# A change to a kernel

A Trainium2 kernel in raw Bass. Each change is traced through the code before it is run; then its result is given, and at the end why.

## The inputs

From the reference program:

~~~python
kernel_name = 'mk_cond_resid_d1_seqx_r2_73e926'
_drawn_inputs = setup_inputs
def setup_inputs(seed: int=0):
    np.random.seed(seed)
    _w = jnp.asarray
    def _rec_inputs():
        import jax
        import jax.numpy as jnp
        _rk = jax.random.key(seed)
        x = 0.0001044 + 1 * jax.random.normal(jax.random.fold_in(_rk, 1), (16, 512, 512), jnp.float32)
        _lenS = 512 - jax.random.randint(jax.random.fold_in(_rk, 7), (16,), 0, max(1, 512 // 4) + 1, jnp.int32)
        _lenS2 = 512 - jax.random.randint(jax.random.fold_in(_rk, 8), (16,), 0, max(1, 512 // 4) + 1, jnp.int32)
        cond_1024 = 0.00141218 + 0.997886 * jax.random.normal(jax.random.fold_in(_rk, 11), (16, 512), jnp.float32)
        return (x, cond_1024)
    x, cond_1024 = _rec_inputs()
    def _L0_cond_setup():
        import jax, jax.numpy as jnp
        import numpy as np
        B, T, C = (64, 256, 512)
        key = jax.random.key(seed)
        ks = jax.random.split(key, 17)
        s_in = 1.0 / np.sqrt(C)
        def lin(kw, kb, fan_in):
            s = 1.0 / np.sqrt(fan_in)
            W = jax.random.uniform(kw, (C, fan_in), jnp.float32, -s, s)
            b = jax.random.uniform(kb, (C,), jnp.float32, -s, s)
            return (W, b)
        Wxz, bxz = lin(ks[0], ks[1], C)
        Whz, bhz = lin(ks[2], ks[3], C)
        Wxr, bxr = lin(ks[4], ks[5], C)
        Whr, bhr = lin(ks[6], ks[7], C)
        Wxh, bxh = lin(ks[8], ks[9], C)
        Whh, bhh = lin(ks[10], ks[11], C)
        Whq, bhq = lin(ks[12], ks[13], C)
        X = jax.random.normal(ks[14], (B, T, C), jnp.float32)
        h0 = jax.random.normal(ks[15], (B, C), jnp.float32)
        return {'X': X, 'h0': h0, 'Wxz': Wxz, 'bxz': bxz, 'Whz': Whz, 'bhz': bhz, 'Wxr': Wxr, 'bxr': bxr, 'Whr': Whr, 'bhr': bhr, 'Wxh': Wxh, 'bxh': bxh, 'Whh': Whh, 'bhh': bhh, 'Whq': Whq, 'bhq': bhq}
    _L0_cond_all = _L0_cond_setup()
    _L0_cond_in = {k: v for k, v in _L0_cond_all.items() if k in ('Wxz', 'bxz', 'Whz', 'bhz', 'Wxr', 'bxr', 'Whr', 'bhr', 'Wxh', 'bxh', 'Whh', 'bhh', 'Whq', 'bhq')}
    del _L0_cond_all
    return {'x': x, 'cond_1024': cond_1024, 'L0_cond_Wxz': _L0_cond_in['Wxz'], 'L0_cond_bxz': _L0_cond_in['bxz'], 'L0_cond_Whz': _L0_cond_in['Whz'], 'L0_cond_bhz': _L0_cond_in['bhz'], 'L0_cond_Wxr': _L0_cond_in['Wxr'], 'L0_cond_bxr': _L0_cond_in['bxr'], 'L0_cond_Whr': _L0_cond_in['Whr'], 'L0_cond_bhr': _L0_cond_in['bhr'], 'L0_cond_Wxh': _L0_cond_in['Wxh'], 'L0_cond_bxh': _L0_cond_in['bxh'], 'L0_cond_Whh': _L0_cond_in['Whh'], 'L0_cond_bhh': _L0_cond_in['bhh'], 'L0_cond_Whq': _L0_cond_in['Whq'], 'L0_cond_bhq': _L0_cond_in['bhq']}
def setup_inputs(seed=0):
    import zlib
    import numpy as np
    out = dict(_drawn_inputs(seed))
    spreads = {}
    factors = {'cond_1024': 3.353,
     'L0_cond_bxz': 22.801,
     'L0_cond_Whz': 4.098,
     'L0_cond_bhz': 24.378,
     'L0_cond_Wxr': 8.0,
     'L0_cond_bxr': 200.0,
     'L0_cond_Whr': 8.0,
     'L0_cond_bhr': 200.0,
     'L0_cond_bxh': 4.701,
     'L0_cond_bhh': 4.614}
    for name, (base, spread) in spreads.items():
        noise = np.random.default_rng([zlib.crc32(name.encode()), seed]).standard_normal(out[name].shape)
        drawn = base * np.exp(spread * noise) if base else spread * noise
        out[name] = jnp.asarray(drawn.astype(out[name].dtype))
    for name, factor in factors.items():
        out[name] = (out[name] * factor).astype(out[name].dtype)
    return out
~~~

## The kernel

This version passes the check below. Lines that stand in the diff are not repeated here, as marked.

~~~python
from contextlib import ExitStack
# ... lines 2 to 36 stand in the diff
        z_gate = sb("z_gate", [P, G, B])
        z_not = sb("z_not", [P, G, B])
# ... lines 39 to 59 stand in the diff
        pre_done = [sem("r_pre_done"), sem("z_pre_done"), sem("h_pre_done")]
        r_turned = [sem(f"r_turned{h}") for h in range(N)]
        z_turned = sem("z_turned")
        h_turned = [sem(f"h_turned{h}") for h in range(N)]
        r_ready = [sem(f"r_ready{h}") for h in range(N)]
        z_ready = sem("z_ready")
        cand_ready = [sem(f"cand_ready{h}") for h in range(N)]
        reset_ready = [sem(f"reset_ready{h}") for h in range(N)]
        fresh_ready = [sem(f"fresh_ready{h}") for h in range(N)]
        state_ready = [sem(f"state_ready{h}") for h in range(N)]
# ... lines 70 to 140 stand in the diff
                            pe.wait_ge(state_ready[h], t + 1)
                        if m == a and g == H:
                            pe.wait_ge(reset_ready[h], t + 1)
# ... lines 144 to 273 stand in the diff
    import concourse.bacc as _bacc
    from concourse import mybir as _mybir
# ... lines 276 to 312 stand in the diff
~~~

## The check

Each version is built for the chip and then run in the instruction-level simulator with its race detector on. The run must end, and the outputs must be finite and agree with the reference within bounds. A version can fail by a data race, a semaphore race, a deadlock, NaN or inf, wrong values, a read of memory that it has not written, or a refusal by the build. The simulator fills memory that was never written with NaN and refuses most reads of bytes that still belong to an earlier tile.

## Change 1, to the kernel above

~~~diff
--- before.py
+++ after.py
@@ -2,35 +2,73 @@
 import concourse.bass as bass
 from concourse import mybir
 F32 = mybir.dt.float32
+F32R = mybir.dt.float32r
 ALU = mybir.AluOpType
 ACT = mybir.ActivationFunctionType
 P = 128
 G = 4
 Q = 32
 B = 16
-PAIRS = 8
-TS = 2 * PAIRS
 C = G * P
+HI, LO = range(2)
 R, Z, H = range(3)
+GATES = 3 * G
+UNITS = [(HI, w, m) for m in range(G) for w in (HI, LO)] + [(LO, HI, m) for m in range(G)]
+U = len(UNITS)
 PARTS = [(0, 1), (1, 2), (2, 4)]
 N = len(PARTS)
+TS = 32
+YS = P // B
+Y_PLACES = (6, 7)
+X_PLACES = tuple(s for s in range(YS) if s not in Y_PLACES)
+PIECES = 2 * G
+WQ_STEP = 4
 def gru(nc, x_t, x_res, h0, w_x, w_h, w_q, b_gate, b_out, out):
-    tiles = x_t.shape[0]
-    pairs = tiles * PAIRS
+    blocks = x_res.shape[0]
+    steps = blocks * YS
+    pairs = steps // 2
+    tiles = [(0, TS // 2)] + [(s, TS) for s in range(TS // 2, steps - TS // 2, TS)] + [(steps - TS // 2, TS // 2)]
+    last_tile = len(tiles) - 1
+    def tile_of(t):
+        return (t + TS // 2) // TS
+    def x_work(t):
+        n = tile_of(t)
+        start, size = tiles[n]
+        s = t - start
+        if n == last_tile:
+            return []
+        if n == 0:
+            return [(1, s - 2, 0, U)] if 2 <= s < 2 + GATES else []
+        if s % YS in Y_PLACES:
+            return []
+        u = ((s // YS) * len(X_PLACES) + s % YS) * (U // 2)
+        return [(n + 1, u // U, u % U, u % U + U // 2)]
+    def x_done(t):
+        return [(d, k) for d, k, _, end in x_work(t) if end == U]
+    def y_work(t):
+        u, s = t // YS - 1, t % YS
+        if u < 0 or s not in Y_PLACES:
+            return []
+        a = Y_PLACES.index(s) * (U // 2)
+        return [(u, a, a + U // 2)]
     with ExitStack() as ctx:
-        def sb(name, shape):
-            return ctx.enter_context(nc.sbuf_tensor(name, shape, F32))
+        def sb(name, shape, dt=F32):
+            return ctx.enter_context(nc.sbuf_tensor(name, shape, dt))
+        def bank(name):
+            return ctx.enter_context(nc.psum_tensor(name, [P, 512], F32))
         def sem(name):
             return ctx.enter_context(nc.semaphore(name))
-        wx = [sb(f"wx{g}", [P, G, C]) for g in range(3)]
+        w_part = [[sb(f"w_part{g}{a}", [P, G, C], F32R) for a in (HI, LO)] for g in range(4)]
         wh = [sb(f"wh{g}", [P, G, C]) for g in range(3)]
-        wq = sb("wq", [P, G, C])
-        bias_in = sb("bias_in", [P, 2, 3, P])
-        bias_rows = sb("bias_rows", [P, 3, P])
-        bias_out = sb("bias_out", [P, P])
-        xt = sb("xt", [P, 2, PAIRS, G, Q])
-        y_io = sb("y_io", [P, 2, PAIRS, P])
+        bias_in = sb("bias_in", [P, 2, GATES])
+        bias_gate = sb("bias_gate", [P, GATES])
+        bias_out = sb("bias_out", [P, C])
+        x_part = [[sb(f"x_part{n}{a}", [P, G, TS * B], F32R) for a in (HI, LO)] for n in range(2)]
+        x_raw = sb("x_raw", [P, G, TS * B // 2])
+        x_gate = sb("x_gate", [P, 2, 3, G, TS * B])
+        y_io = sb("y_io", [P, 2, C])
         states = sb("states", [P, 2, G, 3 * B])
+        s_part = [sb(f"s_part{a}", [P, 2, G, P], F32R) for a in (HI, LO)]
         reset_state = sb("reset_state", [P, G, 2 * B])
         pre_t = [sb(f"pre_t{g}", [P, G, Q]) for g in range(3)]
         r_gate = sb("r_gate", [P, G, B])
@@ -39,21 +77,30 @@
         cand = sb("cand", [P, G, B])
         kept = sb("kept", [P, G, B])
         fresh = sb("fresh", [P, G, B])
-        pre = [ctx.enter_context(nc.psum_tensor(f"pre{a}", [P, 3, 512], F32)) for a in range(2)]
-        y_bank = [ctx.enter_context(nc.psum_tensor(f"y_bank{a}", [P, 512], F32)) for a in range(2)]
+        rh_bank = [bank(f"rh_bank{a}") for a in range(2)]
+        z_bank = [bank(f"z_bank{a}") for a in range(2)]
+        x_bank = [bank(f"x_bank{a}") for a in range(2)]
+        y_bank = [bank(f"y_bank{a}") for a in range(2)]
         zeroed = sem("zeroed")
-        wx_loaded = [sem(f"wx_loaded{g}") for g in range(3)]
+        wx_loaded = [sem(f"wx_loaded{g}") for g in range(4)]
         wh_loaded = [sem(f"wh_loaded{g}") for g in range(3)]
-        wq_loaded = sem("wq_loaded")
-        bias_loaded = sem("bias_loaded")
+        w_hi_ready = sem("w_hi_ready")
+        w_lo_ready = sem("w_lo_ready")
+        bias_gate_loaded = sem("bias_gate_loaded")
+        bias_out_loaded = sem("bias_out_loaded")
         bias_ready = sem("bias_ready")
         h0_loaded = sem("h0_loaded")
         banks_primed = sem("banks_primed")
-        pre_filled = sem("pre_filled")
-        y_filled = sem("y_filled")
-        xt_loaded = [sem("xt_loaded0"), sem("xt_loaded1")]
-        xt_used = sem("xt_used")
-        y_loaded = [sem("y_loaded0"), sem("y_loaded1")]
+        x_loaded = sem("x_loaded")
+        x_hi_ready = sem("x_hi_ready")
+        x_lo_ready = sem("x_lo_ready")
+        x_projected = sem("x_projected")
+        x_copied = sem("x_copied")
+        x_put = [sem(f"x_put_{g}") for g in "rzh"]
+        residual_loaded = [sem("residual_loaded0"), sem("residual_loaded1")]
+        residual_ready = sem("residual_ready")
+        s_hi_ready = sem("s_hi_ready")
+        s_lo_ready = sem("s_lo_ready")
         y_projected = sem("y_projected")
         y_added = sem("y_added")
         stored = [sem("stored0"), sem("stored1")]
@@ -70,71 +117,136 @@
         block = ctx.enter_context(nc.Block())
         def flat(t):
             return t.rearrange("p m b -> p (m b)")
-        def state_of(k, s):
-            return states[:, (k + 1) % 2, :, 2 * B:3 * B] if s == 0 else states[:, k % 2, :, B:2 * B]
+        def gate_bank(g, par):
+            return z_bank[par][:, 0:P] if g == Z else rh_bank[par][:, (0 if g == R else P):(P if g == R else 2 * P)]
+        def state_before(t):
+            par = t // 2 % 2
+            return states[:, 1 - par, :, 2 * B:3 * B] if t % 2 == 0 else states[:, par, :, B:2 * B]
+        def state_after(t):
+            return state_before(t + 1)
+        def s_cols(t):
+            return slice(t % YS * B, (t % YS + 1) * B)
+        def w_raw(g):
+            return x_gate[:, 1, H if g == 3 else g]
+        def x_piece(d, c):
+            half, m = divmod(c, G)
+            cols = tiles[d][1] * B // 2
+            return m, slice(half * cols, (half + 1) * cols)
+        def raw_piece(d, c):
+            m, cols = x_piece(d, c)
+            if d < 2:
+                return (x_raw if d == 0 else x_gate[:, 1, Z])[:, m, cols]
+            return x_raw[:, m, 0:cols.stop - cols.start]
+        def split_work(t):
+            n = tile_of(t)
+            start, size = tiles[n]
+            s = t - start
+            pieces = [(1, s * G + c) for c in range(G)] if n == 0 and s < 2 else []
+            if n + 2 <= last_tile and s % (size // 2) >= size // 2 - G:
+                pieces.append((n + 2, s // (size // 2) * G + s % (size // 2) - (size // 2 - G)))
+            return pieces
         @block.sync
         def _(sp):
-            def load_xt(n):
-                sp.dma_start(xt[:, n % 2], x_t[n]).then_inc(xt_loaded[n % 2], 16)
-            def load_res(n):
-                sp.dma_start(y_io[:, n % 2], x_res[n]).then_inc(y_loaded[n % 2], 16)
-            load_xt(0)
-            sp.dma_start(wx[R][:], w_x[R]).then_inc(wx_loaded[R], 16)
-            for j in range(G):
-                rows = slice(Q * j, Q * (j + 1))
-                sp.dma_start(bias_in[rows].rearrange("p a g c -> p (a g c)"),
-                             b_gate[j:j + 1].to_broadcast([Q, 6 * P])).then_inc(bias_loaded, 16)
-                sp.dma_start(bias_out[rows], b_out[j:j + 1].to_broadcast([Q, P])).then_inc(bias_loaded, 16)
-            sp.dma_start(wx[Z][:], w_x[Z]).then_inc(wx_loaded[Z], 16)
-            sp.dma_start(wx[H][:], w_x[H]).then_inc(wx_loaded[H], 16)
-            sp.wait_ge(zeroed, 2)
-            sp.dma_start(states[:, 1, :, 2 * B:3 * B], h0).then_inc(h0_loaded, 16)
+            def load_x(to, start, count):
+                sp.dma_start(to[:, :, 0:count * B], x_t[:, :, start * B:(start + count) * B]).then_inc(x_loaded, 16)
+            def load_half_x(d, half):
+                start, size = tiles[d]
+                sp.wait_ge(x_lo_ready, d * PIECES + half * G if (d, half) != (2, 0) else PIECES)
+                load_x(x_raw, start + half * size // 2, size // 2)
+            def load_residual(u):
+                sp.dma_start(y_io[:, u % 2], x_res[u]).then_inc(residual_loaded[u % 2], 16)
+            def load_wx(g):
+                sp.dma_start(w_raw(g), w_q if g == 3 else w_x[g]).then_inc(wx_loaded[g], 16)
+            def store(u):
+                sp.wait_ge(y_added, 2 * (u + 1))
+                sp.dma_start(out[u], y_io[:, u % 2]).then_inc(stored[u % 2], 16)
+            load_x(x_raw, *tiles[0])
+            load_wx(R)
+            sp.dma_start(bias_in[:], b_gate).then_inc(bias_gate_loaded, 16)
+            load_wx(Z)
+            load_wx(H)
             for g in range(3):
                 sp.dma_start(wh[g][:], w_h[g]).then_inc(wh_loaded[g], 16)
-            sp.dma_start(wq[:], w_q).then_inc(wq_loaded, 16)
-            load_res(0)
-            load_xt(1)
-            load_res(1)
-            for n in range(tiles):
-                if n + 2 < tiles:
-                    sp.wait_ge(xt_used, n + 1)
-                    load_xt(n + 2)
-                sp.wait_ge(y_added, PAIRS * (n + 1))
-                sp.dma_start(out[n], y_io[:, n % 2]).then_inc(stored[n % 2], 16)
-                if n + 2 < tiles:
-                    sp.wait_ge(stored[n % 2], 16 * (n // 2 + 1))
-                    load_res(n + 2)
-            for n in range(2):
-                sp.wait_ge(stored[n], 16 * (tiles // 2))
+                if g == R:
+                    sp.wait_ge(zeroed, 2)
+                    sp.dma_start(states[:, 1, :, 2 * B:3 * B], h0).then_inc(h0_loaded, 16)
+            sp.wait_ge(w_lo_ready, 2 * G)
+            load_x(x_gate[:, 1, Z], *tiles[1])
+            sp.wait_ge(w_lo_ready, 3 * G)
+            load_wx(3)
+            sp.dma_start(bias_out[:], b_out.to_broadcast([P, C])).then_inc(bias_out_loaded, 16)
+            for u in range(2):
+                load_residual(u)
+            for u in range(blocks):
+                n = tile_of(u * YS)
+                place = u - tiles[n][0] // YS
+                if n + 2 <= last_tile and place * YS in (0, tiles[n][1] // 2):
+                    load_half_x(n + 2, place > 0)
+                if u >= 2:
+                    store(u - 2)
+                    sp.wait_ge(stored[u % 2], (u // 2) * 16)
+                    load_residual(u)
+            for u in (blocks - 2, blocks - 1):
+                store(u)
+            for half in range(2):
+                sp.wait_ge(stored[half], blocks // 2 * 16)
         @block.gpsimd
         def _(pool):
+            def take_x_lo(d, c):
+                m, cols = x_piece(d, c)
+                pool.wait_ge(x_hi_ready, d * PIECES + c + 1)
+                nc.gpsimd.tensor_tensor(x_part[d % 2][LO][:, m, cols], raw_piece(d, c),
+                                        x_part[d % 2][HI][:, m, cols].bitcast(F32), ALU.subtract
+                                        ).then_inc(x_lo_ready, 1)
+            def add_bias(u):
+                pool.wait_ge(residual_loaded[u % 2], (u // 2 + 1) * 16)
+                nc.gpsimd.tensor_tensor(y_io[:, u % 2], y_io[:, u % 2], bias_out[:], ALU.add
+                                        ).then_inc(residual_ready, 1)
             nc.gpsimd.memset(states[:], 0.0).then_inc(zeroed, 1)
             nc.gpsimd.memset(reset_state[:], 0.0).then_inc(zeroed, 1)
+            pool.wait_ge(bias_out_loaded, 16)
+            for t in range(steps):
+                n = tile_of(t)
+                s = t - tiles[n][0]
+                for d, c in split_work(t):
+                    take_x_lo(d, c)
+                if t % YS == 0 and t >= YS:
+                    add_bias(t // YS - 1)
+                pool.wait_ge(s_hi_ready, t + 1)
+                nc.gpsimd.tensor_tensor(s_part[LO][:, t // YS % 2, :, s_cols(t)], state_after(t),
+                                        s_part[HI][:, t // YS % 2, :, s_cols(t)].bitcast(F32), ALU.subtract
+                                        ).then_inc(s_lo_ready, 1)
+            add_bias(blocks - 1)
         @block.tensor
         def _(pe):
-            def project_x(k, g, first, end):
-                n, tp = divmod(k, PAIRS)
-                for m in range(first, end):
-                    for j in range(G):
-                        mm = nc.tensor.matmul(pre[k % 2][Q * j:Q * (j + 1), g, 0:P], xt[:, n % 2, tp, m, :],
-                                              wx[g][:, m, P * j:P * (j + 1)], start=False, stop=(m == G - 1),
-                                              skip_group_check=True)
-                if tp == PAIRS - 1 and g == H and end == G:
-                    mm.then_inc(xt_used, 1)
-            def project_y(k):
-                if k == 0:
-                    pe.wait_ge(wq_loaded, 16)
-                pe.wait_ge(y_filled, k + 1)
-                for m in range(G):
-                    for j in range(G):
-                        mm = nc.tensor.matmul(y_bank[k % 2][Q * j:Q * (j + 1), 0:P], states[:, k % 2, m, B:3 * B],
-                                              wq[:, m, P * j:P * (j + 1)], start=False, stop=(m == G - 1),
-                                              skip_group_check=True)
-                mm.then_inc(y_projected, 1)
-            def recur(g, k, s):
-                t = 2 * k + s
+            def project_x(d, k, first, end):
+                g, m_out = divmod(k, G)
+                cols = tiles[d][1] * B
+                if first == 0 and d * GATES + k >= 2:
+                    pe.wait_ge(x_copied, d * GATES + k - 1)
+                for u in range(first, end):
+                    a, w, m = UNITS[u]
+                    mm = nc.tensor.matmul(x_bank[k % 2][:, 0:cols], w_part[g][w][:, m, P * m_out:P * (m_out + 1)],
+                                          x_part[d % 2][a][:, m, 0:cols], start=(u == 0), stop=(u == U - 1))
+                if end == U:
+                    mm.then_inc(x_projected, 1)
+            def project_y(u, first, end):
+                if first == 0:
+                    pe.wait_ge(s_lo_ready, (u + 1) * YS)
+                    if u >= 2:
+                        pe.wait_ge(y_added, 2 * (u - 1))
+                for k in range(first, end):
+                    a, w, m = UNITS[k]
+                    mm = nc.tensor.matmul(y_bank[u % 2][:], s_part[a][:, u % 2, m, :], w_part[3][w][:, m, :],
+                                          start=(k == 0), stop=(k == U - 1))
+                if end == U:
+                    mm.then_inc(y_projected, 1)
+            def recur(g, t):
+                par, s = t // 2 % 2, t % 2
                 if t == 0:
                     pe.wait_ge(wh_loaded[g], 16)
+                if s == 0:
+                    pe.wait_ge(x_put[g], t // 2 + 1)
                 for m in range(G):
                     for h, (a, _) in enumerate(PARTS):
                         if m == a and g == R:
@@ -144,130 +256,176 @@
                     if g == H:
                         of = reset_state[:, m, B:2 * B] if s == 0 else reset_state[:, m, :]
                     else:
-                        of = states[:, (k + 1) % 2, m, 2 * B:3 * B] if s == 0 else states[:, k % 2, m, 0:2 * B]
+                        of = states[:, 1 - par, m, 2 * B:3 * B] if s == 0 else states[:, par, m, 0:2 * B]
                     rows = B if s == 0 else 2 * B
                     for j in range(G):
-                        mm = nc.tensor.matmul(pre[k % 2][Q * j:Q * j + rows, g, 0:P], of,
+                        mm = nc.tensor.matmul(gate_bank(g, par)[Q * j:Q * j + rows], of,
                                               wh[g][:, m, P * j:P * (j + 1)], start=False, stop=(m == G - 1),
                                               skip_group_check=True)
                 mm.then_inc(pre_done[g], 1)
             pe.wait_ge(zeroed, 2)
-            for a in range(2):
-                for j in range(G):
-                    for g in range(3):
-                        nc.tensor.matmul(pre[a][Q * j:Q * (j + 1), g, 0:P], reset_state[:, 0, :],
-                                         flat(reset_state[:]), start=True, stop=True)
-                    mm = nc.tensor.matmul(y_bank[a][Q * j:Q * (j + 1), 0:P], reset_state[:, 0, :],
-                                          flat(reset_state[:]), start=True, stop=True)
+            for par in range(2):
+                for g in range(3):
+                    for j in range(G):
+                        mm = nc.tensor.matmul(gate_bank(g, par)[Q * j:Q * (j + 1)], reset_state[:, 0, :],
+                                              flat(reset_state[:]), start=(g != H), stop=True,
+                                              skip_group_check=(g == H))
             mm.then_inc(banks_primed, 1)
-            pe.wait_ge(xt_loaded[0], 16)
-            pe.wait_ge(pre_filled, 1)
+            pe.wait_ge(x_lo_ready, PIECES)
             for g in range(3):
-                pe.wait_ge(wx_loaded[g], 16)
-                project_x(0, g, 0, G)
-            for k in range(pairs):
-                more = k + 1 < pairs
-                n, tp = divmod(k + 1, PAIRS)
-                recur(R, k, 0)
-                recur(Z, k, 0)
-                if more:
-                    if tp == 0:
-                        pe.wait_ge(xt_loaded[n % 2], 16 * (n // 2 + 1))
-                    pe.wait_ge(pre_filled, k + 2)
-                    project_x(k + 1, R, 0, 1)
-                recur(H, k, 0)
-                if k > 0:
-                    project_y(k - 1)
-                if more:
-                    project_x(k + 1, R, 1, G)
-                recur(R, k, 1)
-                recur(Z, k, 1)
-                if more:
-                    project_x(k + 1, Z, 0, 1)
-                recur(H, k, 1)
-                if more:
-                    project_x(k + 1, Z, 1, G)
-                    project_x(k + 1, H, 0, G)
-            for h in range(N):
-                pe.wait_ge(state_ready[h], 2 * pairs + 1)
-            project_y(pairs - 1)
+                pe.wait_ge(w_lo_ready, (g + 1) * G)
+                for m_out in range(G):
+                    project_x(0, g * G + m_out, 0, U)
+            for t in range(steps):
+                recur(R, t)
+                recur(Z, t)
+                recur(H, t)
+                for d, k, first, end in x_work(t):
+                    if k == 0 and first == 0:
+                        pe.wait_ge(x_lo_ready, (d + 1) * PIECES)
+                    project_x(d, k, first, end)
+                for u, first, end in y_work(t):
+                    if u == 0 and first == 0:
+                        pe.wait_ge(w_lo_ready, 4 * G)
+                    project_y(u, first, end)
+            project_y(blocks - 1, 0, U)
         @block.scalar
         def _(act):
-            def fill_pre(k):
-                nc.scalar.copy(pre[k % 2][:, :, 0:P], bias_rows[:]).then_inc(pre_filled, 1)
-            def fill_y(k):
-                if k >= 2:
-                    act.wait_ge(y_added, k - 1)
-                nc.scalar.copy(y_bank[k % 2][:, 0:P], bias_out[:]).then_inc(y_filled, 1)
+            def take_w_hi(g, m):
+                if m == 0:
+                    act.wait_ge(wx_loaded[g], 16)
+                nc.scalar.copy(w_part[g][HI][:, m], w_raw(g)[:, m]).then_inc(w_hi_ready, 1)
+            def take_x_hi(d, c):
+                m, cols = x_piece(d, c)
+                if c % G == 0:
+                    act.wait_ge(x_loaded, (d + 1 if d < 2 else 2 * d - 1 + c // G) * 16)
+                nc.scalar.copy(x_part[d % 2][HI][:, m, cols], raw_piece(d, c)).then_inc(x_hi_ready, 1)
+            def copy_x_gate(d, k):
+                g, m_out = divmod(k, G)
+                cols = tiles[d][1] * B
+                act.wait_ge(x_projected, d * GATES + k + 1)
+                if (d, k) == (1, H * G):
+                    act.wait_ge(w_lo_ready, 4 * G)
+                if d >= 2 and k == 0:
+                    act.wait_ge(x_put[H], tiles[d - 1][0] // 2)
+                nc.scalar.activation(x_gate[:, d % 2, g, m_out, 0:cols], x_bank[k % 2][:, 0:cols], ACT.Identity,
+                                     bias=bias_gate[:, k:k + 1]).then_inc(x_copied, 1)
+            for c in range(PIECES):
+                take_x_hi(0, c)
+            for g in range(3):
+                for m in range(G):
+                    take_w_hi(g, m)
             act.wait_ge(bias_ready, 1)
-            act.wait_ge(banks_primed, 1)
-            fill_pre(0)
-            fill_pre(1)
-            for k in range(pairs):
-                for s in range(2):
-                    t = 2 * k + s
-                    mine = slice(B * s, B * (s + 1))
-                    for h, (a, b) in enumerate(PARTS):
-                        act.wait_ge(r_turned[h], t + 1)
-                        nc.scalar.activation(r_gate[:, a:b], pre_t[R][:, a:b, mine], ACT.Sigmoid
-                                             ).then_inc(r_ready[h], 1)
-                    act.wait_ge(z_turned, t + 1)
-                    nc.scalar.activation(z_not[:], pre_t[Z][:, :, mine], ACT.Sigmoid, scale=-1.0)
-                    nc.scalar.activation(z_gate[:], pre_t[Z][:, :, mine], ACT.Sigmoid).then_inc(z_ready, 1)
-                    for h, (a, b) in enumerate(PARTS):
-                        act.wait_ge(h_turned[h], t + 1)
-                        nc.scalar.activation(cand[:, a:b], pre_t[H][:, a:b, mine], ACT.Tanh
-                                             ).then_inc(cand_ready[h], 1)
-                    if s == 0:
-                        fill_y(k)
-                    elif k + 2 < pairs:
-                        fill_pre(k + 2)
+            for k in range(GATES):
+                copy_x_gate(0, k)
+            for t in range(steps):
+                n = tile_of(t)
+                s = t - tiles[n][0]
+                mine = slice(B * (t % 2), B * (t % 2 + 1))
+                if t:
+                    for d, k in x_done(t - 1):
+                        copy_x_gate(d, k)
+                for d, c in split_work(t):
+                    take_x_hi(d, c)
+                if WQ_STEP <= t < WQ_STEP + G:
+                    take_w_hi(3, t - WQ_STEP)
+                for h, (a, b) in enumerate(PARTS):
+                    act.wait_ge(r_turned[h], t + 1)
+                    nc.scalar.activation(r_gate[:, a:b], pre_t[R][:, a:b, mine], ACT.Sigmoid).then_inc(r_ready[h], 1)
+                act.wait_ge(z_turned, t + 1)
+                nc.scalar.activation(z_gate[:], pre_t[Z][:, :, mine], ACT.Sigmoid).then_inc(z_ready, 1)
+                nc.scalar.activation(z_not[:], pre_t[Z][:, :, mine], ACT.Sigmoid, scale=-1.0)
+                for h, (a, b) in enumerate(PARTS):
+                    act.wait_ge(h_turned[h], t + 1)
+                    nc.scalar.activation(cand[:, a:b], pre_t[H][:, a:b, mine], ACT.Tanh).then_inc(cand_ready[h], 1)
+                act.wait_ge(state_ready[N - 1], t + 2)
+                if t % YS == 0 and t >= 2 * YS:
+                    act.wait_ge(y_projected, t // YS - 1)
+                nc.scalar.copy(s_part[HI][:, t // YS % 2, :, s_cols(t)], state_after(t)).then_inc(s_hi_ready, 1)
         @block.vector
         def _(dve):
-            def turn(g, k, part, done):
+            def take_w_lo(g, m):
+                dve.wait_ge(w_hi_ready, g * G + m + 1)
+                nc.vector.tensor_tensor(w_part[g][LO][:, m], w_raw(g)[:, m], w_part[g][HI][:, m].bitcast(F32),
+                                        ALU.subtract).then_inc(w_lo_ready, 1)
+            def take_x_lo(d, c):
+                m, cols = x_piece(d, c)
+                dve.wait_ge(x_hi_ready, d * PIECES + c + 1)
+                nc.vector.tensor_tensor(x_part[d % 2][LO][:, m, cols], raw_piece(d, c),
+                                        x_part[d % 2][HI][:, m, cols].bitcast(F32), ALU.subtract
+                                        ).then_inc(x_lo_ready, 1)
+            def put_x(g, k):
+                n = tile_of(2 * k)
+                cols = slice((2 * k - tiles[n][0]) * B, (2 * k + 2 - tiles[n][0]) * B)
+                if 2 * k == tiles[n][0]:
+                    dve.wait_ge(x_copied, n * GATES + (g + 1) * G)
+                nc.vector.transpose(gate_bank(g, k % 2).rearrange("p (m i) -> p m i", m=G),
+                                    x_gate[:, n % 2, g, :, cols]).then_inc(x_put[g], 1)
+            def turn(g, t, part, done):
                 a, b = part
-                nc.vector.transpose(flat(pre_t[g][:, a:b]), pre[k % 2][:, g, Q * a:Q * b]).then_inc(done, 1)
-            def add_y(k):
-                n, tp = divmod(k, PAIRS)
-                if tp == 0:
-                    dve.wait_ge(y_loaded[n % 2], 16 * (n // 2 + 1))
-                dve.wait_ge(y_projected, k + 1)
-                nc.vector.tensor_tensor(y_io[:, n % 2, tp, :], y_bank[k % 2][:, 0:P], y_io[:, n % 2, tp, :], ALU.add
+                nc.vector.transpose(flat(pre_t[g][:, a:b]), gate_bank(g, t // 2 % 2)[:, Q * a:Q * b]).then_inc(done, 1)
+            def add_y(u, half):
+                if half == 0:
+                    dve.wait_ge(y_projected, u + 1)
+                    dve.wait_ge(residual_ready, u + 1)
+                cols = slice(half * C // 2, (half + 1) * C // 2)
+                nc.vector.tensor_tensor(y_io[:, u % 2, cols], y_bank[u % 2][:, cols], y_io[:, u % 2, cols], ALU.add
                                         ).then_inc(y_added, 1)
-            dve.wait_ge(bias_loaded, 8 * 16)
-            nc.vector.tensor_tensor(bias_rows[:], bias_in[:, 0], bias_in[:, 1], ALU.add).then_inc(bias_ready, 1)
+            for c in range(PIECES):
+                take_x_lo(0, c)
+            for g in range(3):
+                for m in range(G):
+                    take_w_lo(g, m)
+                if g == R:
+                    dve.wait_ge(bias_gate_loaded, 16)
+                    nc.vector.tensor_tensor(bias_gate[:], bias_in[:, 0], bias_in[:, 1], ALU.add
+                                            ).then_inc(bias_ready, 1)
+            dve.wait_ge(banks_primed, 1)
             dve.wait_ge(h0_loaded, 16)
+            put_x(R, 0)
+            put_x(H, 0)
+            dve.wait_ge(x_put[H], 1)
             for h in range(N):
                 dve.sem_inc(state_ready[h], 1)
-            for k in range(pairs):
-                for s in range(2):
-                    t = 2 * k + s
-                    old, new = state_of(k, s), state_of(k + s, 1 - s)
-                    dve.wait_ge(pre_done[R], t + 1)
-                    for h in range(N):
-                        turn(R, k, PARTS[h], r_turned[h])
-                    for h, (a, b) in enumerate(PARTS):
-                        dve.wait_ge(r_ready[h], t + 1)
-                        nc.vector.tensor_tensor(reset_state[:, a:b, B:2 * B], r_gate[:, a:b], old[:, a:b], ALU.mult
-                                                ).then_inc(reset_ready[h], 1)
-                    dve.wait_ge(pre_done[Z], t + 1)
-                    turn(Z, k, (0, G), z_turned)
-                    dve.wait_ge(z_ready, t + 1)
-                    nc.vector.tensor_tensor(kept[:], z_gate[:], old, ALU.mult)
-                    dve.wait_ge(pre_done[H], t + 1)
-                    for h in range(N):
-                        turn(H, k, PARTS[h], h_turned[h])
-                    for h, (a, b) in enumerate(PARTS):
-                        dve.wait_ge(cand_ready[h], t + 1)
-                        nc.vector.tensor_tensor(fresh[:, a:b], z_not[:, a:b], cand[:, a:b], ALU.mult
-                                                ).then_inc(fresh_ready[h], 1)
-                    for h, (a, b) in enumerate(PARTS):
-                        dve.wait_ge(fresh_ready[h], t + 1)
-                        nc.vector.tensor_tensor(new[:, a:b], fresh[:, a:b], kept[:, a:b], ALU.add
-                                                ).then_inc(state_ready[h], 1)
-                    if s == 1 and k > 0:
-                        add_y(k - 1)
-            add_y(pairs - 1)
+            put_x(Z, 0)
+            for t in range(steps):
+                k, s = divmod(t, 2)
+                mine = slice(B * s, B * (s + 1))
+                old, new = state_before(t), state_after(t)
+                if k + 1 < pairs:
+                    for g in ((R, Z) if s == 0 else (H,)):
+                        put_x(g, k + 1)
+                if WQ_STEP <= t < WQ_STEP + G:
+                    take_w_lo(3, t - WQ_STEP)
+                dve.wait_ge(pre_done[R], t + 1)
+                for h in range(N):
+                    turn(R, t, PARTS[h], r_turned[h])
+                for h, (a, b) in enumerate(PARTS):
+                    dve.wait_ge(r_ready[h], t + 1)
+                    nc.vector.tensor_tensor(reset_state[:, a:b, B:2 * B], r_gate[:, a:b], old[:, a:b], ALU.mult
+                                            ).then_inc(reset_ready[h], 1)
+                dve.wait_ge(pre_done[Z], t + 1)
+                turn(Z, t, (0, G), z_turned)
+                if t % YS < 2 and t >= 2 * YS:
+                    add_y(t // YS - 2, t % YS)
+                dve.wait_ge(z_ready, t + 1)
+                nc.vector.tensor_tensor(kept[:], z_gate[:], old, ALU.mult)
+                dve.wait_ge(pre_done[H], t + 1)
+                for h in range(N):
+                    turn(H, t, PARTS[h], h_turned[h])
+                for h, (a, b) in enumerate(PARTS):
+                    dve.wait_ge(cand_ready[h], t + 1)
+                    nc.vector.tensor_tensor(fresh[:, a:b], z_not[:, a:b], cand[:, a:b], ALU.mult
+                                            ).then_inc(fresh_ready[h], 1)
+                if t >= 4:
+                    dve.wait_ge(s_lo_ready, t - 3)
+                for h, (a, b) in enumerate(PARTS):
+                    dve.wait_ge(fresh_ready[h], t + 1)
+                    nc.vector.tensor_tensor(new[:, a:b], fresh[:, a:b], kept[:, a:b], ALU.add
+                                            ).then_inc(state_ready[h], 1)
+            for u in (blocks - 2, blocks - 1):
+                for half in range(2):
+                    add_y(u, half)
 _W = "L0_cond_"
 def kernel(**inputs):
     import numpy as _np
@@ -276,37 +434,35 @@
     from concourse.bass_utils import run_bass_kernel_spmd as _run
     x = _np.asarray(inputs["x"])
     batch, steps, chans = x.shape
-    tiles = steps // TS
+    blocks = steps // YS
     def by_block(v):
         return v.reshape(*v.shape[:-1], G, Q, G).swapaxes(-1, -2).reshape(v.shape)
-    def weight(name, blocked):
-        w = _np.asarray(inputs[_W + name]).T.reshape(P, G, C)
-        return by_block(w) if blocked else w
+    def by_group(v):
+        return v.reshape(*v.shape[:-1], P, G).swapaxes(-1, -2).reshape(v.shape)
+    def weight(name, order=lambda v: v):
+        return order(_np.asarray(inputs[_W + name]).T.reshape(P, G, C))
     def bias(name):
-        return by_block(_np.asarray(inputs[_W + name])).reshape(G, P)
-    steps_first = x.reshape(batch, tiles, PAIRS, 2, chans)
+        return _np.asarray(inputs[_W + name]).reshape(P, G)
     data = {
-        "x_t": steps_first.reshape(batch, tiles, PAIRS, 2, P, G).transpose(1, 4, 2, 5, 3, 0
-                                                                         ).reshape(tiles, P, PAIRS, G, Q),
-        "x_res": steps_first.reshape(batch, tiles, PAIRS, 2, G, P).transpose(1, 4, 3, 0, 2, 5
-                                                                           ).reshape(tiles, P, PAIRS, P),
+        "x_t": x.reshape(batch, steps, P, G).transpose(2, 3, 1, 0).reshape(P, G, steps * batch),
+        "x_res": x.reshape(batch, blocks, YS, chans).transpose(1, 2, 0, 3).reshape(blocks, P, chans),
         "h0": _np.asarray(inputs["cond_1024"]).T.reshape(P, G, batch),
-        "b_gate": _np.stack([bias(a + g) for a in ("bx", "bh") for g in "rzh"], axis=1).reshape(G, 6 * P),
-        "b_out": _np.asarray(inputs[_W + "bhq"]).reshape(G, P),
-        "w_q": weight("Whq", False),
+        "b_gate": _np.stack([_np.concatenate([bias(a + g) for g in "rzh"], axis=1) for a in ("bx", "bh")], axis=1),
+        "b_out": _np.asarray(inputs[_W + "bhq"]).reshape(1, chans),
+        "w_q": weight("Whq"),
     }
     for g in "rzh":
-        data["w_x" + g] = weight("Wx" + g, True)
-        data["w_h" + g] = weight("Wh" + g, True)
+        data["w_x" + g] = weight("Wx" + g, by_group)
+        data["w_h" + g] = weight("Wh" + g, by_block)
     nc = _bacc.Bacc("TRN2", target_bir_lowering=False, num_devices=1)
     arrays, a = {}, {}
     for name, v in data.items():
         v = _np.ascontiguousarray(v)
         arrays[f"in_{name}"] = v
         a[name] = nc.dram_tensor(f"in_{name}", v.shape, _mybir.dt.from_np(v.dtype), kind="ExternalInput").ap()
-    out = nc.dram_tensor("out", (tiles, P, PAIRS, P), _mybir.dt.float32, kind="ExternalOutput").ap()
+    out = nc.dram_tensor("out", (blocks, P, chans), _mybir.dt.float32, kind="ExternalOutput").ap()
     gru(nc, a["x_t"], a["x_res"], a["h0"], [a["w_x" + g] for g in "rzh"], [a["w_h" + g] for g in "rzh"], a["w_q"],
         a["b_gate"], a["b_out"], out)
     r = _run(nc, [arrays], core_ids=[0])
-    y = _np.asarray(r.results[0]["out"]).reshape(tiles, G, 2, batch, PAIRS, P)
-    return _np.ascontiguousarray(y.transpose(3, 0, 4, 2, 1, 5)).reshape(batch, steps, chans)
+    y = _np.asarray(r.results[0]["out"]).reshape(blocks, YS, batch, chans)
+    return _np.ascontiguousarray(y.transpose(2, 0, 1, 3)).reshape(batch, steps, chans)
~~~

### Trace

1. The hunks in order.
- Constants and tile lists: F32R, UNITS (12 products), TS=32, YS=8, `x_work`, `y_work`.
- Buffers: `w_part`, `x_part`, `x_raw`, `x_gate`, `y_io`, `s_part`.
- PSUM: `rh_bank`, `z_bank`, `x_bank`, `y_bank`, two of each.
- Semaphores: one `x_loaded` for all x loads, `x_hi_ready`, `x_lo_ready`, `x_put`, `x_copied`, `s_hi_ready`, `s_lo_ready`, a pair `residual_loaded`.
- SP: x, weight, residual loads and stores.
- Pool: low parts and output bias.
- PE: projections, recurrence, priming.
- ACT: high parts, gate copies, `z_gate` before `z_not`.
- DVE: low parts, `put_x`, turns, state, `add_y`.
- Host: layouts.

2. Space. `w_part` takes 65536 bytes, `wh` 24576, `x_part` 32768, `x_gate` 49152, `x_raw` 4096, `y_io` 4096, `s_part` 8192 and the rest about 7300, near 191 KiB. The Trainium skill's SBUF page gives about 208 KiB usable. PSUM is eight tensors of one 2 KiB bank each, exactly full.

3. Tiles. With 512 steps, blocks=64 and tiles are (0,16), fifteen of 32 from 16, then (496,16); `last_tile`=16. `tile_of(15)`=0, `tile_of(16)`=1, `tile_of(496)`=16. Tile 0 projects tile 1 at s=2..13, twelve outputs. A middle tile uses 24 places of 6 units, 144=12*12. Tile 15 projects tile 16 with 256 columns. Every output is covered once.

4. Are priming and accumulation sound with R and H sharing a bank? R's four quadrants use start=True; H's use start=False on disjoint columns, whose bits R has just cleared, so zeros overwrite and set bits. `put_x` then seeds by DVE and the start=False matmuls add. The bits stay set, since no later start=True touches those banks.

5. Can DVE and PE meet in an rh bank? `put_x(R, k + 1)` at t=2k and `put_x(H, k + 1)` at t=2k+1 use the other parity from PE's current pair. PE enters that bank at t=2k+2 only after `state_ready[h]` >= t+1, given by DVE after both puts. Within a step, H waits for `reset_ready[0]`, after all R turns. At the start, `dve.wait_ge(x_put[H], 1)` precedes the state increments. It closes.

6. Layout: `put_x` gives row 32j+q, column 32m+i the value for channel 4(32j+i)+m. `by_block` puts the same channel at 128j+32m+i, while `by_group` and `bias(...).reshape(P, G)` put channel 4p+m at output m, partition p. They agree. The split multiplies hi*hi, hi*lo and lo*hi, dropping only lo*lo. GpSimd's operands are all SBUF.

7. `x_bank` reuse: projection i waits `x_copied` >= i-1, covering i-2. (1,2) at t=4 needs 13, given when ACT copies (1,0) at t=3. The R part of tile 2's first pair is put at t=46 with `x_copied` >= 28; ACT copies the output ended at t=45 at the top of t=46. `copy_x_gate(2, 0)` waits `x_put[H]` >= 8, reached by pair 7 at t=13. No cycle.

8. `x_gate[:, 1]` as staging: raw tile 1 enters Z after `w_lo_ready` >= 8; raw wq enters H after 12. The Z overwrite follows PE's `x_lo_ready` >= 16; the H overwrite waits for `w_lo_ready` >= 16, produced at t=4..7. Closed.

9. State and output. `state_after(t)` reuses the bytes of t-4, guarded by `s_lo_ready` >= t-3. `s_part` half b%2 waits for `y_projected` >= b-1. `project_y(u)` waits for `y_added` >= 2(u-1); for u=63 that is 124, given by `add_y(61)`. Each `y_io` half goes load, Pool bias, DVE add, store, `stored` wait, next load; final `stored` is 32*16=512. `z_not` now follows the `z_ready` increment, yet its reader waits for `cand_ready`, which ACT gives later in its FIFO. This holds.

10. Now `x_loaded`, shared by every x load. ACT waits 16 for tile 0, 32 for tile 1, 48 for (2, first half), 64 for (2, second half). Can increments of a later load meet an earlier wait? Load 0 completes before load 1 is issued: `w_lo_ready` >= 8 follows DVE's tile 0 low parts, which follow ACT's wait for 16.

11. After `load_x(x_gate[:, 1, Z], *tiles[1])` SP waits `w_lo_ready` >= 12, issues wq, bias and two residuals, and enters u=0 with n=0, place=0. That calls `load_half_x(2, False)`, whose wait is `x_lo_ready` >= `PIECES`=8, because `(d, half) != (2, 0)` is false. Value 8 means only tile 0's pieces. Does any of this wait for load 1? `w_lo_ready` 12 comes from the H weights via `wx_loaded[H]`. ACT's wait for 32 comes at t=0 in `take_x_hi(1, 0)`, and no SP wait derives from it. So load 1 and load (2,0) can both be in flight, each adding 16 above the base 16.

12. ACT's threshold 32 is then reachable by a mixture, such as 9 from tile 1 and 7 from (2,0), while tile 1's data is incomplete. The DMA page of the Trainium skill says completion is not FIFO for an issuing engine, and that two DMAs in flight on one semaphore can satisfy the earlier wait early. Issue order on SP closes nothing.

13. The other x loads: (2,1) waits for `x_lo_ready` >= 20, after (2,0) was consumed; (3,0) waits 24, (3,1) 28. Each follows consumption of its predecessor. The bytes of `x_raw` are also free at value 8, so (2,0) corrupts no data itself; the fault is confined to the count. Residual loads have a semaphore per parity, so their overlap is harmless.

14. Forecast. Placement, arithmetic, bank use and the wait chains hold. The one open place is `x_loaded` >= 32, which increments from two unordered DMAs can meet. It lies at the first time step, before any other candidate, so a semaphore race is the expected report. The remaining doubt is whether the detector treats two DMAs of one queue as ordered.

Verdict before the run: it fails with a semaphore race (chance of passing: 27 in 100).

### Result

The version failed with a semaphore race.

~~~text
SemaphoreRace: Activation (I-33860) waits for semaphore $115 x_loaded >= 32, which can be met by SP (I-63) (incremented it to 32) and also by SP (I-70) (incremented it to 48): on hardware the wait may pass after either.
~~~

## Trying a fix

Steps 11 and 12 found this fault. The message's ACT wait, `x_loaded` >= 32, is that of `take_x_hi(1, 0)`; SP I-63 is the load of tile 1, and SP I-70 is load (2, 0). The latter's wait at 8 must be raised until it implies that ACT's wait has passed.

~~~diff
--- before.py
+++ after.py
@@ -152,5 +152,5 @@
             def load_half_x(d, half):
                 start, size = tiles[d]
-                sp.wait_ge(x_lo_ready, d * PIECES + half * G if (d, half) != (2, 0) else PIECES)
+                sp.wait_ge(x_lo_ready, d * PIECES + half * G)
                 load_x(x_raw, start + half * size // 2, size // 2)
             def load_residual(u):
~~~

Load (2, 0) now waits for `x_lo_ready` >= 16. Pool's tile 1 increments follow `x_hi_ready` >= 9, which ACT gives after its wait for 32, so I-70 is ordered after that wait. Pool reaches 16 at t=1, needing no later SP work, and ACT first needs load (2, 0) at t=4, so no cycle forms. Later loads keep their thresholds and no space is added. A second fault hidden behind the first is the main risk. Chance of passing: 86 in 100.

The patched version passed the check.

The run confirms that waiting for all eight pieces of tile 1 before load (2, 0) removes the race in the check; it was not run on a chip. The patch cures the fault but over-orders: `x_lo_ready` >= `PIECES + 1` would place load (2, 0) after ACT's wait. Either wait gives up the overlap of the two loads. "must be raised" is false: a semaphore of its own for tile 1's load also separates the counts.

## Why change 1 failed

An increment that a wait did not count is safe if ordered after the wait, or after the increments that it counted; load (2, 0) had neither order. The Trainium skill's DMA page supports harm: DMAs in flight on one semaphore can fill an earlier wait's count early. Before the change, `xt_loaded` had one semaphore per parity, and `xt_used` held back each reuse. A chip could copy unlanded bytes of tile 1; not run.

The trace in hindsight. The forecast before the run was right, and steps 11 and 12 decided it. One phrase is false. Step 11 says of ACT's wait "no SP wait derives from it". Of all SP waits this fails: the (2,1) load waits for `x_lo_ready` >= 20, which needs tile 1's pieces. It is true only of the waits before the (2,0) load, which is what the finding needs. The result settles the doubt of step 14: issue by SP alone does not order the completions of these two DMAs for the detector. The pass of the patched version bears this out, since it changed only that one wait.

To carry over. When a DMA load shares a semaphore with earlier loads and a wait takes only the earlier loads' count, check that what stands in front of the load implies that this wait has passed, or that the increments which that wait counts have arrived; otherwise give the load a semaphore of its own. A wait that only shows the destination free does not order the counts.
